# A change to a kernel

A Trainium2 kernel in raw Bass. Each change is traced through the code before it is run; then its result is given, and at the end why.

## The inputs

From the reference program:

~~~python
kernel_name = 'mk_early_fusion_embed_d1_tok_img256_r4_ad0d34'
~~~

The reference program's inputs, by name, type and shape:

~~~text
x: float32 [8, 64, 128, 128]
x_txt: int32 [8, 77]
itok_BS_0_4999: int32 [8, 77]
fside_BS_outcomes: float32 [8, 77]
fside_BS_delta_ts: float32 [8, 77]
L0_tok_W_q: float32 [64, 64]
L0_tok_W_k: float32 [64, 64]
L0_tok_W_v: float32 [64, 64]
L0_tok_W_o1: float32 [64, 16]
L0_tok_b_o1: float32 [16]
L0_tok_ln_g: float32 [16]
L0_tok_ln_b: float32 [16]
L0_tok_W_o2: float32 [16, 16]
L0_tok_b_o2: float32 [16]
L0_txt_h_qa: float32 [5000, 64]
L0_txt_h_v: float32 [2000, 64]
L0_txt_h_r: float32 [1250, 64]
L0_txt_E_type_w: float32 [3, 16]
L0_txt_W_o: float32 [1]
L0_txt_W_delta: float32 [1]
L0_txt_W_proj_w: float32 [64, 82]
L0_txt_W_proj_b: float32 [64]
L0_txt_ln_gamma: float32 [64]
L0_txt_ln_beta: float32 [64]
L0_attn_Wk: float32 [64, 64]
L0_attn_Wq: float32 [64, 64]
L0_attn_Wv: float32 [64, 64]
L0_attn_Wlr: float32 [64, 1]
L0_attn_blr: float32 [1]
L0_attn_Ws: float32 [2, 64, 64]
L0_attn_bs: float32 [2, 64]
L0_ffn_router_w1: float32 [64, 32]
L0_ffn_router_b1: float32 [32]
L0_ffn_router_w2: float32 [32, 6]
L0_ffn_router_b2: float32 [6]
L0_ffn_expert_w1: float32 [6, 64, 64]
L0_ffn_expert_b1: float32 [6, 64]
L0_ffn_expert_w2: float32 [6, 64, 64]
L0_ffn_expert_b2: float32 [6, 64]
L0_ffn_expert_w3: float32 [6, 64, 64]
L0_ffn_expert_b3: float32 [6, 64]
~~~

## The kernel

This version passes the check below. Parts that the changes do not touch are left out, as marked.

~~~python
from contextlib import ExitStack
import concourse.bass as bass
import numpy as np
from concourse import mybir
F32 = mybir.dt.float32
BF16 = mybir.dt.bfloat16
I32 = mybir.dt.int32
U32 = mybir.dt.uint32
ALU = mybir.AluOpType
ACT = mybir.ActivationFunctionType
AX = mybir.AxisListType.X
P = 128
IMAGES, C, H, W = 8, 64, 128, 128
GRID = H // 4
CHUNKS = 8
POINTS = 8
HEADS = 8
DH = C // HEADS
HID = C // 4
SLOTS = IMAGES + 1
GROUP = 3
COLS = CHUNKS * C
PAIRS = CHUNKS // 2
TXT_B, TXT_L = 8, 77
TXT_CHUNKS = 5
TXT_ROWS = 5000
TYPE_DIM = 16
CAT = C + TYPE_DIM + 3
EXPERTS = 6
RH = 32
EPAIRS = EXPERTS // 2
LR, WD, MAX_ALR = 0.001, 0.01, 0.1
LN_EPS = 1e-5
RING = 4
ROUT = 2 * EXPERTS
PRIME = 8
GELU_C, GELU_A = 0.7978845608028654, 0.044715
ROUND = 8388608.0
RSQRT_SEED = 1597463007.0
EARLY = [("ident", 128), ("wq2", 128), ("wo1", 2 * HID), ("wo2", 128), ("wk2", 128), ("wv2", 128),
         ("bo1", 128), ("lng", 128), ("lnb", 128), ("bo2", 128), ("refw", 32), ("refpx", 16)]
LATE = [("mk", 128), ("mv", 128), ("mlr", 128), ("mq", 128), ("mw1", 128), ("mw2", 128), ("mw2t", 128),
# ... lines 43 to 48 left out
def columns(entries):
    at, where = 0, {}
    for name, n in entries:
        where[name] = (at, n)
        at += n
    return where, at
def build(nc, x_pairs, x_ref, early, late, txt_idx, txt_table, type_table, out):
    with ExitStack() as ctx:
        def sb(name, shape, dt=F32):
            return ctx.enter_context(nc.sbuf_tensor(name, shape, dt))
        def bank(name):
            return ctx.enter_context(nc.psum_tensor(name, [P, 512], F32))
        sems = {}
        def sem(name):
            if name not in sems:
                sems[name] = ctx.enter_context(nc.semaphore(name))
            return sems[name]
        w_early = sb("w_early", [P, columns(EARLY)[1]])
        w_late = sb("w_late", [P, columns(LATE)[1]])
        def par(name, rows=P):
            tile, entries = (w_early, EARLY) if name in dict(EARLY) else (w_late, LATE)
            at, n = columns(entries)[0][name]
            return tile[0:rows, at:at + n]
        txt_i = sb("txt_i", [P, 2 * TXT_CHUNKS], I32)
        txt_row = sb("txt_row", [P, TXT_CHUNKS], I32)
        txt_cat = sb("txt_cat", [P, TXT_CHUNKS, CAT])
        xref = sb("xref", [P, 4, CHUNKS, C])
        xrefw = sb("xrefw", [P, 4, CHUNKS, C])
        qfT = sb("qfT", [P, COLS])
        qry_next = sb("qry_next", [P, COLS])
        qry = sb("qry", [P, COLS])
        oh = sb("oh", [P, 128])
        ot = sb("ot", [P, 128])
        otanh = sb("otanh", [P, 128])
        ogT = sb("ogT", [P, 128])
        refb = sb("refb", [P, CHUNKS, POINTS, 2])
        px = sb("px", [P, CHUNKS * POINTS, 2])
        corner = sb("corner", [P, CHUNKS * POINTS, 2])
        frac = sb("frac", [P, 2, CHUNKS * POINTS, 2])
        wts_next = sb("wts_next", [P, CHUNKS * POINTS, 2, 2])
        row_next = sb("row_next", [P, CHUNKS * POINTS])
        row_base = sb("row_base", [P, 1])
        row = sb("row", [P, CHUNKS * POINTS], I32)
        stat = sb("stat", [P, 8, CHUNKS])
        var = sb("var", [P, 2, CHUNKS])
        rstd = sb("rstd", [P, 2, CHUNKS])
        newton = sb("newton", [P, 2, CHUNKS])
        seed = sb("seed", [P, 2, CHUNKS], I32)
        gath = sb("gath", [P, RING, POINTS, 4 * C])
        gathw = sb("gathw", [P, 2, 4, POINTS * C])
        smpT = sb("smpT", [P, 2, 512])
        qk = sb("qk", [P, POINTS * C])
        score = sb("score", [P, 2, POINTS, HEADS])
        prob = sb("prob", [P, 2, POINTS, HEADS])
        av = sb("av", [P, POINTS * C])
        ha = sb("ha", [P, 4, HEADS])
        ho = sb("ho", [P, C])
        h_all = sb("h_all", [P, SLOTS + 1, COLS])
        q_all = sb("q_all", [P, SLOTS, COLS])
        T = {n: sb("t_" + n, [P, COLS]) for n in
             "u uT k0 sg1 s1 k1 d1 sg2 s2 d2 res lr dp dz2 dz1 k1t dz2t dz1t sq".split()}
# ... lines 110 to 116 left out
        npar = sb("npar", [P, 2 * C + 2])
        junk = sb("junk", [P, COLS])
        nw = sb("nw", [P, 2, 128])
        hnb = sb("hnb", [P, 2])
        hb = sb("hb", [P, 3])
        ring = gath[:, :, :, :].rearrange("p r a b -> p r (a b)")
        e1 = ring[:, 0, :].rearrange("p (k n) -> p k n", k=2)
        e2 = ring[:, 1:3, :].rearrange("p r n -> p (r n)")[:, 0:6 * COLS].rearrange("p (k x n) -> p k x n", k=3, x=2)
        e2r = ring[:, 3, :].rearrange("p (k x n) -> p k x n", k=2, x=2)
        rhT = sb("rhT", [P, 2, COLS // 2])
        NE = CHUNKS * EXPERTS
# ... lines 128 to 137 left out
        rout = sb("rout", [P, GROUP, NE])
        routT = xref[0:ROUT, :, :, :].rearrange("p k n c -> p (k n c)")[:, 0:GROUP * COLS].rearrange("p (k n) -> p k n", k=GROUP)
        spread = xrefw[:, 0:GROUP, :, :].rearrange("p k n c -> p k (n c)")
        shares = gathw[:, :, :, :].rearrange("p a (b x) n -> p (a b) x n", x=2)
        rout_out = nc.dram_tensor("rout_out", (SLOTS, ROUT, COLS), F32, kind="Internal").ap()
        b_smp = bank("b_smp")
        b_kv = ctx.enter_context(nc.psum_tensor("b_kv", [P, 2 * COLS], F32))
        b_k = b_kv[:, 0:COLS]
        b_v = [b_kv[:, COLS:2 * COLS], bank("b_v1")]
        b_w = bank("b_w")
        b_aux = [bank("b_aux0"), bank("b_aux1"), bank("b_aux2")]
        NW = CHUNKS * POINTS * 4
        wts = b_w[:, 0:NW].rearrange("p (n k) -> p n k", n=CHUNKS)
        refw = b_w[:, NW:NW + 32]
        params_in, txt_in, late_in, ready = sem("params_in"), sem("txt_in"), sem("late_in"), sem("ready")
        ref_in, ref_used = sem("ref_in"), sem("ref_used")
        gathered = [sem(f"gathered{k}") for k in range(RING)]
        txt_gathered, rows_txt = sem("txt_gathered"), sem("rows_txt")
        rows_a, rows_b = sem("rows_a"), sem("rows_b")
        issued_a, issued_b = sem("issued_a"), sem("issued_b")
        weighed, summed, smp_copied, kv_made = sem("weighed"), sem("summed"), sem("smp_copied"), sem("kv_made")
        scored, exped, attended = sem("scored"), sem("exped"), sem("attended")
        keys_read = sem("keys_read")
        qry_moved = sem("qry_moved")
        s_dve, s_act = sem("s_dve"), sem("s_act")
        def made(name):
            return sem("made_" + name)
        def read(name):
            return sem("read_" + name)
        AUX = ["grad", "qf", "off1", "qry", "u", "og", "k0", "off2", "z1", "v", "z2", "lr", "q", "hq", "k1t", "dk", "dz2t", "dz1t"]
        AUX_Q = [n for n in AUX if n in ("qf", "qry", "off1", "og", "off2")]
        AUX_B = ["grad", "u", "z1", "k0", "z2", "v", "lr", "q", "hq", "k1t", "dk", "dz2t", "dz1t"]
        bank_of = {n: b_aux[k % 3] for k, n in enumerate(AUX)}
        def user_before(name, order):
            k = order.index(name)
            same = [n for n in order if bank_of[n] is bank_of[name]]
            earlier = [n for n in same if order.index(n) < k]
            return (earlier[-1], True) if earlier else (same[-1], False)
        UNITS = EPAIRS * SLOTS
        ROUNDS = UNITS + 4
        BATCH = [[0], [1, 2], [3, 4, 5], [6, 7, 8]]
        BATCH_OF = {s: b for b, slots in enumerate(BATCH) for s in slots}
        SETS = 6
        e1_bank, e2_bank, y_bank = b_kv, [b_v[1], b_smp], b_aux[2]
        SHARES = 4
        PE_ROUNDS = {-1: ([("z1", 0), ("z1", 1), ("z1", 2), ("z2", 0), ("z1", 3), ("z1", 4), ("z2", 1), ("z2", 2), ("z1", 5), ("ce", 0), ("ce", 1), ("va", 0), ("z2", 3), ("ce", 2), ("va", 1), ("rb", 0), ("va", 2), ("rh", 0), ("z1", 6)], [], []),
# ... lines 184 to 200 left out
        ACT_ROUNDS = {-1: ([("g1", 0), ("g1", 1), ("g1", 2), ("g2", 0), ("g1", 3), ("g1", 4), ("g2", 1), ("g2", 2), ("g1", 5), ("sq", 0), ("uc", 0), ("sq", 1), ("uc", 1), ("g2", 3), ("sq", 2), ("uc", 2), ("rc", 0)], [], []),
# ... lines 202 to 219 left out
        DVE_ROUNDS = {-1: ([("s1", 0), ("k1", 0), ("s1", 1), ("h1", 0)], [], []),
# ... lines 221 to 234 left out
        CAUX = [x for t in sorted(PE_ROUNDS) for part in PE_ROUNDS[t] for x in part]
# ... lines 236 to 247 left out
        TH = [T[n] for n in ("sg1", "sg2", "lr", "s1", "s2", "d2")]
        ZB = [T[n] for n in ("k1", "dp", "dz2", "res", "dz1", "sq")]
        SI = [T[n] for n in ("u", "k0", "uT", "d1", "k1t", "dz2t")]
        def h_of(slot):
            return h_all[:, slot, :]
        def q_of(slot):
            return q_all[:, slot, :]
        def after(eng, event, n):
            if n > 0:
                eng.wait_ge(event, n)
        def phase3_sync(sp):
            def store(s):
                sp.wait_ge(y_done, s + 1)
                sp.dma_start(out[s], h_of(s)).then_inc(stored, 16)
            for t in range(UNITS):
                s, p = t // EPAIRS, t % EPAIRS
                if p == 0:
                    sp.wait_ge(rout_stored[s % GROUP], 16 * (s // GROUP + 1))
                for x in range(2):
                    after(sp, e2r_done[x], t - SHARES + 1)
                for b in range(2):
                    rows = slice(b * EXPERTS + 2 * p, b * EXPERTS + 2 * p + 2)
                    sp.dma_start(shares[b * C:(b + 1) * C, t % SHARES, :, :],
                                 rout_out[s, rows, :].unsqueeze(0).broadcast_to([C, 2, COLS])
                                 ).then_inc(shares_in[t % SHARES], 16)
                if p == EPAIRS - 1 and s > 0:
                    store(s - 1)
            store(SLOTS - 1)
            sp.wait_ge(stored, 16 * SLOTS)
        def phase23_tensor(pe, keep_busy):
            ident = par("ident")
# ... lines 279 to 287 left out
            def c1(name, s):
                n = s + 1
                at = CAUX.index((name, s))
                if at >= 2:
                    before, sb_ = CAUX[at - 2]
                    pe.wait_ge(u2_done if before == "rb" else cread(before), sb_ + 1)
                dst = cbank[(name, s)]
                if name == "z1":
                    last = pe.matmul(dst[:, :], nw[:, 0, :], q_of(s), start=True, stop=True)
                elif name == "z2":
                    pe.wait_ge(k1_done, n)
                    last = pe.matmul(dst[:, :], nw[:, 1, :], q_of(s), start=True, stop=True)
                elif name == "ce":
                    pe.wait_ge(h2_done, n)
                    last = pe.matmul(dst[:, :], par("centre"), h_of(s), start=True, stop=True)
                elif name == "va":
                    pe.wait_ge(square_done, n)
                    for j in range(PAIRS):
                        last = pe.matmul(dst[:, 2 * j:2 * j + 2], ZB[s % SETS][:, j * 128:(j + 1) * 128], par("average"),
                                         start=True, stop=True)
                elif name == "rb":
                    pe.wait_ge(rstd_done, n)
                    for j in range(PAIRS):
                        last = pe.transpose(dst[:, j * 128:(j + 1) * 128],
                                            spread[:, s - BATCH[BATCH_OF[s]][0], j * 128:(j + 1) * 128], ident)
                elif name == "rh":
                    pe.wait_ge(u2_done, n)
                    for b in range(2):
                        last = pe.matmul(dst[half[b], 0:COLS // 2], par("rw1"),
                                         q_of(s)[:, b * (COLS // 2):(b + 1) * (COLS // 2)], start=True, stop=True)
                elif name == "lg":
                    pe.wait_ge(cread("rh"), n)
                    for j in range(PAIRS // 2):
                        last = pe.matmul(dst[:, j * 24:(j + 1) * 24], rhT[:, s % 2, j * 128:(j + 1) * 128],
                                         par("rw2"), start=True, stop=True)
                elif name == "r3":
                    b = BATCH_OF[s]
                    pe.wait_ge(rout_done, b + 1)
                    for j in range(PAIRS):
                        last = pe.transpose(dst[0:ROUT, j * 128:(j + 1) * 128],
                                            rout[:, s - BATCH[b][0], j * ROUT:(j + 1) * ROUT], ident)
                last.then_inc(cmade(name), 1)
            def l1(t):
                s, p = t // EPAIRS, t % EPAIRS
                pe.wait_ge(u2_done, s + 1)
                after(pe, e1_done, t)
                for b in range(2):
                    last = pe.matmul(e1_bank[:, b * COLS:(b + 1) * COLS], par("ew1")[half[b], p * P:(p + 1) * P],
                                     q_of(s)[half[b], :], start=True, stop=True)
                last.then_inc(l1_made, 1)
            def l2(t, x):
                p = t % EPAIRS
                pe.wait_ge(e1_done, t + 1)
                after(pe, e2_done[x], t)
                for k in range(2):
                    b = k if x == 0 else 1 - k
                    last = pe.matmul(e2_bank[x][half[k], :], par("ew2")[half[x], p * C:(p + 1) * C],
                                     e1[half[x], t % 2, b * COLS:(b + 1) * COLS], start=True, stop=True)
                last.then_inc(l2_made[x], 1)
            def eb3(s):
                after(pe, y_done, s)
                pe.wait_ge(cread("r3"), s + 1)
                pe.matmul(y_bank[:, :], par("eb3", ROUT), routT[:, s % GROUP, :], start=True, stop=False,
                          skip_group_check=True).then_inc(sem("eb3_made"), 1)
            def l3(t, x):
# ... lines 353 to 359 left out
                for k in range(2):
                    last = pe.matmul(y_bank[half[k], :], par("ew3")[half[x], p * P + k * C:p * P + (k + 1) * C],
                                     e2r[half[x], t % 2, x ^ k, :], start=False,
                                     stop=(x == 1 and p == EPAIRS - 1), skip_group_check=True)
                last.then_inc(l3_half if x == 0 else l3_made, 1)
            def c1_part(t, part):
                for name, s in PE_ROUNDS.get(t, ([], [], []))[part]:
                    c1(name, s)
            c1_part(-1, 0)
# ... lines 369 to 376 left out
                if t < UNITS:
                    l1(t)
                if 1 <= t <= UNITS:
                    l2(t - 1, 0)
                if t >= 4:
                    l3(t - 4, 1)
                c1_part(t, 1)
                c1_part(t, 2)
        def phase3_scalar(act, copy):
            act.wait_ge(updated, 1)
            def c1(name, s):
                n = s + 1
                if name in ("g1", "g2"):
                    z, layer = ("z1", 0) if name == "g1" else ("z2", 1)
                    act.wait_ge(cmade(z), n)
                    if layer == 0:
                        after(act, u2_done, n - SETS)
                    act.activation(TH[s % SETS][:, :], cbank[(z, s)][:, :], ACT.Tanh, bias=hnb[:, layer:layer + 1], scale=0.5)
                    act.activation(ZB[s % SETS][:, :], cbank[(z, s)][:, :], ACT.Identity, bias=hnb[:, layer:layer + 1],
                                   scale=0.5).then_inc(cread(z), 1)
                if name == "sq":
                    act.wait_ge(cmade("ce"), n)
                    act.activation(ZB[s % SETS][:, :], cbank[("ce", s)][:, :], ACT.Square).then_inc(square_done, 1)
                if name == "uc":
                    copy(q_of(s), cbank[("ce", s)][:, :]).then_inc(cread("ce"), 1)
                if name == "rc":
                    act.wait_ge(cmade("rh"), n)
                    after(act, cmade("lg"), n - 2)
                    act.activation(rhT[:, s % 2, :], cbank[("rh", s)][:, 0:COLS // 2], ACT.Relu, bias=par("rb1")
                                   ).then_inc(cread("rh"), 1)
                if name == "rt":
                    act.wait_ge(cmade("r3"), n)
                    after(act, rout_stored[s % GROUP], 16 * (s // GROUP))
                    after(act, sem("eb3_made"), n - GROUP)
                    copy(routT[:, s % GROUP, :], cbank[("r3", s)][0:ROUT, :]).then_inc(cread("r3"), 1)
                    act.wait_ge(cread("r3"), n)
                    act.dma_start(rout_out[s], routT[:, s % GROUP, :]).then_inc(rout_stored[s % GROUP], 16)
            def routing(name, b):
                w = len(BATCH[b])
                if name == "ex":
                    act.wait_ge(shifted, b + 1)
                    act.activation(pe_[:, 0:w, :], lg[:, 0:w, :], ACT.Exp).then_inc(exp_done, 1)
                if name == "ga":
                    act.wait_ge(gap_done, b + 1)
                    act.activation(top[:, 5, 0:w * CHUNKS], top[:, 4, 0:w * CHUNKS], ACT.Exp).then_inc(gape_done, 1)
            def c1_part(t, part):
                for name, k in ACT_ROUNDS.get(t, ([], [], []))[part]:
                    (routing if name in ("ex", "ga") else c1)(name, k)
            c1_part(-1, 0)
            for t in range(ROUNDS):
                c1_part(t, 0)
                for x in (1, 0):
                    if 1 <= t <= UNITS:
                        u, e = t - 1, 2 * ((t - 1) % EPAIRS) + x
                        act.wait_ge(l2_made[x], u + 1)
                        after(act, e2r_done[x], u - 2)
                        act.activation(e2[:, u % 3, x, :], e2_bank[x][:, :], ACT.Relu,
                                       bias=par("eb2")[:, e:e + 1]).then_inc(e2_done[x], 1)
                    if x == 1 and t < UNITS:
                        act.wait_ge(l1_made, t + 1)
                        for y in range(2):
                            after(act, l2_made[y], t - 1)
                        act.activation(e1[:, t % 2, :], e1_bank[:, :], ACT.Relu,
                                       bias=par("eb1")[:, t % EPAIRS:t % EPAIRS + 1]).then_inc(e1_done, 1)
                    c1_part(t, 2 - x)
        def phase23_vector(dve, steps, step, sync, link, bc, chunked, rsqrt_of, add_bias_sums, add_grads):
            step(dve.memset(nw[:, :, :], 0.0))
            step(dve.tensor_scalar(npar[:, :], par("par"), 1.0 - LR * WD, None, ALU.mult))
# ... lines 445 to 469 left out
            def c1(name, s):
                n = s + 1
                k = s - BATCH[BATCH_OF[s]][0]
                th, zb, si = TH[s % SETS], ZB[s % SETS], SI[s % SETS]
                if name in ("s1", "s2"):
                    dve.wait_ge(cread("z1" if name == "s1" else "z2"), n)
                    if name == "s2":
                        dve.wait_ge(k1_done, n)
                        sync()
                    link(dve.scalar_tensor_tensor(si[:, :], th[:, :], 1.0, zb[:, :], ALU.add, ALU.mult))
                if name == "k1":
                    dve.tensor_tensor(q_of(s), q_of(s), si[:, :], ALU.add).then_inc(k1_done, 1)
                if name == "h1":
                    step(dve.tensor_tensor(h_of(s), h_of(s), si[:, :], ALU.add))
                if name == "h2":
                    sync()
                    dve.tensor_tensor(h_of(s), h_of(s), si[:, :], ALU.add).then_inc(h2_done, 1)
                if name == "ev":
                    dve.wait_ge(cmade("va"), n)
                    dve.tensor_scalar(cvar[:, k, :], cbank[("va", s)][:, 0:CHUNKS], LN_EPS, None, ALU.add
                                      ).then_inc(cread("va"), 1)
                if name == "u2":
                    dve.wait_ge(cmade("rb"), n)
                    dve.wait_ge(cread("ce"), n)
                    dve.tensor_tensor(q_of(s), q_of(s), cbank[("rb", s)][:, :], ALU.mult).then_inc(u2_done, 1)
                if name == "la":
                    dve.wait_ge(cmade("lg"), n)
                    pairs_of = lambda ap, order: ap.rearrange(f"p ({order} x) -> p j b x", b=2, j=2)
                    dve.tensor_tensor(pairs_of(lg[:, k, :], "b j"), pairs_of(cbank[("lg", s)][:, 0:NE], "j b"),
                                      pairs_of(par("rb2"), "b j"), ALU.add).then_inc(cread("lg"), 1)
            def routing(name, b):
# ... lines 501 to 504 left out
                def pick(which, best):
                    link(dve.tensor_reduce(best, v3(prb), AX, ALU.max))
                    link(dve.tensor_tensor(v3(key), v3(prb), bc(best, EXPERTS), ALU.is_equal))
                    link(dve.tensor_tensor(key[:, 0:w, :], key[:, 0:w, :],
                                           par("first").unsqueeze(1).broadcast_to([P, w, NE]), ALU.mult))
                    link(dve.tensor_reduce(tops(7), v3(key), AX, ALU.max))
                    link(dve.tensor_tensor(v3(hot[:, which, :, :]), v3(key), bc(tops(7), EXPERTS), ALU.is_equal))
# ... lines 512 to 521 left out
                if name == "sh":
                    dve.wait_ge(cread("lg"), BATCH[b][-1] + 1)
                    link(dve.tensor_reduce(tops(0), v3(lg), AX, ALU.max))
                    dve.tensor_tensor(v3(lg), v3(lg), bc(tops(0), EXPERTS), ALU.subtract).then_inc(shifted, 1)
                if name == "be":
                    dve.wait_ge(exp_done, b + 1)
# ... lines 528 to 553 left out
            def c1_part(t, part):
                for name, k in DVE_ROUNDS.get(t, ([], [], []))[part]:
                    (routing if name in ("ns", "sh", "be", "se", "we") else c1)(name, k)
# ... lines 557 to 575 left out
        def _(sp):
            sp.dma_start(w_early[:, :], early).then_inc(params_in, 16)
            sp.dma_start(xref[:, :, :, :].rearrange("p k n c -> p (k n c)"), x_ref[0]).then_inc(ref_in, 16)
            sp.dma_start(txt_i[:, :], txt_idx).then_inc(txt_in, 16)
            sp.dma_start(w_late[:, :], late).then_inc(late_in, 16)
            for s in ([ref_used, rows_a, rows_b, issued_a, issued_b, weighed, summed, smp_copied, kv_made,
                       qry_moved] + [made(n) for n in AUX] + [read(n) for n in AUX]
                      + [sem(n) for n in ("hidden_done", "gelu_square", "gelu_arg", "gelu_tanh", "gelu_done", "mean_done", "var_done", "rstd_done",
                                          "normed", "sg1_done", "sg2_done", "dz2_done", "dz1_done")]):
                sp.sem_inc(s, PRIME)
            for s in (keys_read, scored, exped, sem("bias_summed")):
                sp.sem_inc(s, PRIME - 1)
            sp.sem_inc(attended, PRIME - 2)
            with sp.Fori(0, IMAGES) as i:
                sp.wait_ge(ref_used, i + (PRIME + 1))
                sp.dma_start(xref[:, :, :, :].rearrange("p k n c -> p (k n c)"),
                             x_ref[bass.ds(i + 1, 1)].rearrange("a p n -> (a p) n")).then_inc(ref_in, 16)
            phase3_sync(sp)
        @block.gpsimd
        def _(pool):
            def gather(dst, table, index, done, index_used=None):
                pool.indirect_dma_start(dst, None, table, bass.IndirectOffsetOnAxis(ap=index.bitcast(U32), axis=0),
                                        engine_sem=index_used).then_inc(done, 16)
            pool.wait_ge(txt_in, 16)
            pool.wait_ge(rows_txt, 1)
            for j in range(TXT_CHUNKS):
                gather(txt_cat[:, j, 0:C], txt_table, txt_row[:, j:j + 1], txt_gathered)
                gather(txt_cat[:, j, C:C + TYPE_DIM], type_table, txt_i[:, j:j + 1], txt_gathered)
            with pool.Fori(0, IMAGES) as i:
                for c in range(CHUNKS):
                    if c == 0:
                        pool.wait_ge(rows_a, i + (PRIME + 1))
                    if c == CHUNKS // 2:
                        pool.wait_ge(rows_b, i + (PRIME + 1))
                    pool.wait_ge(weighed, i * CHUNKS + (PRIME + c - RING + 1))
                    pool.sem_inc(sem("slots_taken"), 1)
                    for n in range(POINTS):
                        k = c * POINTS + n
                        used = {(3, 7): issued_a, (7, 7): issued_b}.get((c, n))
                        gather(gath[:, c % RING, n, :], x_pairs, row[:, k:k + 1], gathered[c % RING], used)
        @block.tensor
        def _(pe):
            ident = par("ident")
            def transpose4(dst, src, width=128):
                for j in range(PAIRS):
                    last = pe.transpose(dst[:, j * 128:(j + 1) * 128], src[:, j * width:j * width + 128], ident)
                return last
            def bank_free(name, order, now, before):
                user, same_turn = user_before(name, order)
                if same_turn:
                    pe.wait_ge(read(user), now(user))
                elif before is not None:
                    pe.wait_ge(read(user), before(user))
            def points_stage(name, order, now, before):
                def mm(dst, lhsT, rhs, **kw):
                    return pe.matmul(dst, lhsT, rhs, start=True, stop=True, **kw)
                bank_free(name, order, now, before)
                dst = bank_of[name]
                if name == "qf":
                    pe.wait_ge(ref_used, now("ref"))
                    for j in range(PAIRS):
                        for k in range(4):
# ... lines 638 to 656 left out
                def mm(w, src):
                    return pe.matmul(dst[:, :], w, src[:, :], start=True, stop=True)
# ... lines 659 to 716 left out
            def keep_busy(n):
                for _ in range(n):
                    pe.matmul(b_smp[:, 0:256], ident, par("gmask"), start=True, stop=True)
# ... lines 720 to 743 left out
            with pe.Fori(0, IMAGES) as i:
                def now(name):
                    ahead = name in AUX_Q or name in ("ref", "g")
                    return i + (PRIME + (2 if ahead else 1))
                def before(name):
                    return i + PRIME
                def sum_corners(c):
                    pe.wait_ge(weighed, i * CHUNKS + (PRIME + c + 1))
                    pe.wait_ge(smp_copied, i * CHUNKS + (PRIME + c))
                    for j in range(PAIRS):
                        for k in range(4):
                            last = pe.matmul(b_smp[:, j * 128:(j + 1) * 128],
                                             gathw[:, c % 2, k, j * 128:(j + 1) * 128], ident,
                                             is_transpose=True, start=(k == 0), stop=(k == 3))
                    last.then_inc(summed, 1)
                def keys_values(c):
                    pe.wait_ge(smp_copied, i * CHUNKS + (PRIME + c + 1))
                    pe.wait_ge(keys_read, i * CHUNKS + (PRIME + c))
                    pe.wait_ge(attended, i * CHUNKS + (PRIME + c - 1))
                    for j in range(PAIRS):
                        cols = slice(j * 128, (j + 1) * 128)
                        pe.matmul(b_k[:, cols], smpT[:, c % 2, cols], par("wk2"), start=True, stop=True)
                        last = pe.matmul(b_v[c % 2][:, cols], smpT[:, c % 2, cols], par("wv2"), start=True, stop=True)
                    last.then_inc(kv_made, 1)
                FIRST = {7: ["dk"]}
                EARLIER = {1: ["qf"], 3: ["u"], 4: ["off2", "z1"], 7: ["dz2t"]}
                LATER = {1: ["off1", "qry"], 3: ["og", "k0"], 4: ["v"], 5: ["z2", "lr", "q"], 6: ["hq", "k1t"],
# ... lines 771 to 784 left out
            gradients(PRIME + IMAGES, AUX, last_now, last_before)
            pe.wait_ge(smp_copied, PRIME + IMAGES * CHUNKS)
            for name in AUX_B[1:]:
                keep_busy({"u": 19, "z1": 2, "z2": 3, "dk": 4, "dz1t": 2}.get(name, 0))
# ... lines 789 to 792 left out
        def _(act):
            chain = [0]
            def link(ins):
                chain[0] += 1
                ins.then_inc(s_act, 1)
                act.wait_ge(s_act, chain[0])
            def copy(dst, src):
                return act.activation(dst, src, ACT.Identity)
            def sigmoid(sg, src, half_bias):
                link(act.activation(sg, src, ACT.Tanh, bias=half_bias, scale=0.5))
                return act.activation(sg, sg, ACT.Copy, bias=0.5, scale=0.5)
            def moved(dst, name, now):
                act.wait_ge(made(name), now(name))
                copy(dst, bank_of[name][:, 0:dst.shape[1]]).then_inc(read(name), 1)
            def squares(slot_ap, now):
                act.wait_ge(sem("mean_done"), now("m"))
                act.sem_inc(sem("squares_started"), 1)
                for c in range(CHUNKS):
                    ins = act.activation(junk[:, c * C:(c + 1) * C], slot_ap[:, c * C:(c + 1) * C], ACT.Square,
                                         bias=stat[:, 1, c:c + 1], accum_out=var[:, 0, c:c + 1])
                ins.then_inc(sem("var_done"), 1)
            def means(slot_ap, n):
                act.wait_ge(attended, n)
                act.sem_inc(sem("means_started"), 1)
                for c in range(CHUNKS):
                    ins = act.activation(T["sq"][:, c * C:(c + 1) * C], slot_ap[:, c * C:(c + 1) * C], ACT.Copy,
                                         scale=-1.0 / C, accum_out=stat[:, 1, c:c + 1])
                ins.then_inc(sem("mean_done"), 1)
            def normalise(dst, src, n):
                act.wait_ge(sem("rstd_done"), n)
                act.sem_inc(sem("normalise_started"), 1)
                for c in range(CHUNKS):
                    ins = act.activation(dst[:, c * C:(c + 1) * C], src[:, c * C:(c + 1) * C], ACT.Identity,
                                         bias=stat[:, 3, c:c + 1], scale=rstd[:, 0, c:c + 1])
                ins.then_inc(sem("normed"), 1)
# ... lines 828 to 888 left out
            with act.Fori(0, IMAGES) as i:
                act.sem_clear(s_act)
                chain[0] = 0
                def now(name):
                    if name == "attended":
                        return i * CHUNKS + PRIME
                    return i + (PRIME + (2 if name in AUX_Q or name == "a" else 1))
                EARLIER = {2: ["squares"], 3: ["square", "normalise", "gelu"], 4: ["k0"], 6: ["sg2", "lr", "q"], 7: ["hq", "k1t"]}
                LATER = {0: ["bias_sums"], 1: ["qf", "means", "qry"], 3: ["u", "og"], 4: ["sg1"], 7: ["dz2t", "dz1t"]}
                def parts(names):
                    for part in names:
                        if part in ("qf", "qry", "square", "gelu", "og"):
                            points_part(part, now)
                        else:
                            mlp_part(part, now, h_all[:, bass.ds(i + 1, 1), :].rearrange("p a n -> p (a n)"),
                                     q_all[:, bass.ds(i, 1), :].rearrange("p a n -> p (a n)"),
                                     h_all[:, bass.ds(i, 1), :].rearrange("p a n -> p (a n)"))
# ... lines 906 to 922 left out
            chain[0] = 0
            act.wait_ge(scored, IMAGES * CHUNKS + PRIME)
            act.activation(prob[:, 1, :, :], score[:, 1, :, :], ACT.Exp, scale=DH ** -0.5).then_inc(exped, 1)
            last_now = lambda name: PRIME + IMAGES + 1
            mlp_part("bias_sums", None, None, None, None)
            act.wait_ge(sem("mean_done"), PRIME + IMAGES + 1)
            act.activation(T["sq"][:, :], T["u"][:, :], ACT.Square).then_inc(sem("var_done"), 1)
            for part in ("u", "sg1", "k0", "sg2", "lr", "q", "hq", "k1t", "dz2t", "dz1t", "bias_sums"):
# ... lines 931 to 933 left out
        def _(dve):
            steps = [0]
            def step(ins):
                steps[0] += 1
                ins.then_inc(s_dve, 1)
                return steps[0]
            def sync():
                dve.wait_ge(s_dve, steps[0])
            def link(ins):
                step(ins)
                sync()
            def bc(ap, n):
                return ap.unsqueeze(len(ap.shape)).broadcast_to(list(ap.shape) + [n])
            def chunked(ap):
                return ap.rearrange("p (n c) -> p n c", n=CHUNKS)
            def rsqrt_of(*tiles, first=True, newtons=3):
                v, y, t, s = (x[:, :, :].rearrange("p a n -> p (a n)") for x in tiles)
                if first:
                    link(dve.tensor_scalar(s, v.bitcast(I32), 1, None, ALU.logical_shift_right))
                    link(dve.tensor_scalar(y.bitcast(I32), s, -1.0, RSQRT_SEED, ALU.mult, ALU.add))
                for _ in range(newtons):
                    link(dve.scalar_tensor_tensor(t, y, -0.5, v, ALU.mult, ALU.mult))
                    link(dve.tensor_tensor(t, t, y, ALU.mult))
                    link(dve.scalar_tensor_tensor(y, t, 1.5, y, ALU.add, ALU.mult))
            def rsqrt():
                rsqrt_of(var, rstd, newton, seed)
            def rsqrt_tokens(n):
                dve.wait_ge(sem("var_done"), n)
                link(dve.tensor_scalar(var[:, 0, :], var[:, 0, :], 1.0 / C, LN_EPS, ALU.mult, ALU.add))
                rsqrt()
                dve.tensor_tensor(stat[:, 3, :], stat[:, 1, :], rstd[:, 0, :], ALU.mult).then_inc(sem("rstd_done"), 1)
            def weigh_reference(now):
                dve.tensor_tensor(xrefw[:, :, :, :].rearrange("p k n c -> p (k n) c"),
                                  xref[:, :, :, :].rearrange("p k n c -> p (k n) c"),
                                  bc(refw, C), ALU.mult).then_inc(ref_used, 1)
            def points_round(r, now, tokens):
                if r == 2:
# ... lines 971 to 1014 left out
            def rows_live(half, now):
                cols = slice(half * 32, half * 32 + 32)
                dve.tensor_scalar(row[:, cols], row_next[:, cols], row_base[:, 0:1], None, ALU.add
                                  ).then_inc((rows_a, rows_b)[half], 1)
            def add_bias_sums(n):
                dve.wait_ge(sem("bias_summed"), n)
                step(dve.tensor_tensor(grad[:, 256:258], grad[:, 256:258], bias_sums[:, :], ALU.add))
            def add_grads(n):
                dve.wait_ge(made("grad"), n)
                dve.wait_ge(read("grad"), n - 1)
                dve.tensor_tensor(grad[:, 0:256], grad[:, 0:256], bank_of["grad"][:, 0:256], ALU.add
                                  ).then_inc(read("grad"), 1)
# ... lines 1027 to 1060 left out
            def scores_and_attention(r, base, dst):
# ... lines 1062 to 1088 left out
                dve.tensor_tensor(dst[:, a * C:(a + 1) * C].rearrange("p (h d) -> p h d", d=DH),
                                  ho[:, :].rearrange("p (h d) -> p h d", d=DH),
                                  bc(ha[:, 2, :], DH), ALU.mult).then_inc(attended, 1)
                if r <= CHUNKS:
                    dve.wait_ge(s_dve, largest)
# ... lines 1094 to 1118 left out
            sync()
            dve.wait_ge(ref_in, 16)
            weigh_reference(first)
            bo2 = par("bo2").rearrange("p (n m a) -> p n m a", n=CHUNKS, a=2)
# ... lines 1123 to 1130 left out
            rows_live(1, None)
            dve.wait_ge(rows_b, PRIME + 1)
            link(dve.tensor_scalar(row_base[:, :], row_base[:, :], float(H * W), None, ALU.add))
            step(dve.tensor_copy(wts[:, :, :].rearrange("p n k -> p (n k)"),
# ... lines 1135 to 1147 left out
            link(dve.tensor_scalar(stat[:, 1, 0:nt], stat[:, 0, 0:nt], -1.0 / C, None, ALU.mult))
            dve.tensor_tensor(tx, proj, bc(stat[:, 1, 0:nt], C), ALU.add).then_inc(read("txt_p"), 1)
            dve.wait_ge(read("txt_p"), 1)
            link(dve.tensor_tensor(ty, tx, tx, ALU.mult))
            link(dve.tensor_reduce(var[:, 0, 0:nt], ty, AX, ALU.add))
            link(dve.tensor_scalar(var[:, 0, :], var[:, 0, :], 1.0 / C, LN_EPS, ALU.mult, ALU.add))
            rsqrt()
            link(dve.tensor_tensor(tx, tx, bc(rstd[:, 0, 0:nt], C), ALU.mult))
            link(dve.tensor_tensor(tx, tx, par("txtg").unsqueeze(1).broadcast_to([P, nt, C]), ALU.mult))
            link(dve.tensor_tensor(h_all[:, 1, 0:nt * C].rearrange("p (n c) -> p n c", n=nt), tx,
                                   par("txtb").unsqueeze(1).broadcast_to([P, nt, C]), ALU.add))
            with dve.Fori(0, IMAGES) as i:
                dve.sem_clear(s_dve)
                steps[0] = 0
                ahead = AUX_Q + ["t", "a", "g", "ref"]
                now = lambda name: i + (PRIME + (2 if name in ahead else 1))
                slot = lambda k: h_all[:, bass.ds(k + 1, 1), :].rearrange("p a n -> p (a n)")
                def weigh(c):
                    if c < RING:
                        dve.wait_ge(gathered[c], i * (2 * 16 * POINTS) + 16 * POINTS)
                    else:
                        dve.wait_ge(gathered[c % RING], i * (2 * 16 * POINTS) + 2 * 16 * POINTS)
                    dve.wait_ge(summed, i * CHUNKS + (PRIME + c - 1))
                    dve.tensor_tensor(gathw[:, c % 2, :, :].rearrange("p k (n c) -> p n k c", n=POINTS),
                                      gath[:, c % RING, :, :].rearrange("p n (k c) -> p n k c", k=4),
                                      bc(wts[:, c, :].rearrange("p (n k) -> p n k", k=4), C), ALU.mult
                                      ).then_inc(weighed, 1)
                for r in range(CHUNKS):
                    weigh(r)
                    if r == 3:
                        points_round("gelu_arg", now, None)
                    if r == 1:
                        dve.wait_ge(qry_moved, i + (PRIME + 1))
                    scores_and_attention(r, i * CHUNKS + PRIME, slot(i) if r < 2 else slot(i + 1))
                    if r == 1:
                        add_bias_sums(i + PRIME)
                        add_grads(i + (PRIME + 1))
                    if r == 0:
                        dve.wait_ge(ref_in, i * 16 + 32)
                        dve.wait_ge(made("qf"), i + (PRIME + 1))
                        weigh_reference(now)
                    if r < 7:
                        mlp_round(r, now, slot(i))
                    points_round(r, now, i + (PRIME + 1))
                    if r == 4:
                        dve.wait_ge(issued_a, i + (PRIME + 1))
                        sync()
                        rows_live(0, now)
                    if r == 7:
                        step(dve.tensor_copy(wts[:, :, :].rearrange("p n k -> p (n k)"),
                                             wts_next[:, :, :, :].rearrange("p n a b -> p (n a b)")))
                        dve.wait_ge(issued_b, i + (PRIME + 1))
                        rows_live(1, now)
                        dve.wait_ge(rows_b, i + (PRIME + 2))
                        step(dve.tensor_scalar(row_base[:, :], row_base[:, :], float(H * W), None, ALU.add))
                        mlp_round(r, now, slot(i))
                sync()
            dve.sem_clear(s_dve)
            steps[0] = 0
            for r in range(CHUNKS, CHUNKS + 2):
                scores_and_attention(r, (IMAGES - 1) * CHUNKS + PRIME, h_all[:, SLOTS, :])
            dve.wait_ge(attended, IMAGES * CHUNKS + PRIME)
            last_now = lambda name: PRIME + IMAGES + 1
            add_bias_sums(PRIME + IMAGES)
            link(dve.tensor_reduce(stat[:, 0, :], chunked(h_all[:, SLOTS, :]), AX, ALU.add))
            link(dve.tensor_scalar(stat[:, 1, :], stat[:, 0, :], -1.0 / C, None, ALU.mult))
            add_grads(PRIME + IMAGES + 1)
            dve.tensor_tensor(chunked(T["u"][:, :]), chunked(h_all[:, SLOTS, :]), bc(stat[:, 1, :], C), ALU.add
                              ).then_inc(sem("mean_done"), 1)
            dve.wait_ge(sem("var_done"), PRIME + IMAGES + 1)
            link(dve.tensor_reduce(var[:, 0, :], chunked(T["sq"][:, :]), AX, ALU.add))
            link(dve.tensor_scalar(var[:, 0, :], var[:, 0, :], 1.0 / C, LN_EPS, ALU.mult, ALU.add))
            rsqrt()
            dve.tensor_tensor(chunked(T["u"][:, :]), chunked(T["u"][:, :]), bc(rstd[:, 0, :], C), ALU.mult
                              ).then_inc(sem("normed"), 1)
            for r in range(5, 8):
                mlp_round(r, last_now, h_all[:, SLOTS, :])
            phase23_vector(dve, steps, step, sync, link, bc, chunked, rsqrt_of, add_bias_sums, add_grads)
def blocks(ms):
    out = np.zeros((sum(m.shape[0] for m in ms), sum(m.shape[1] for m in ms)), np.float32)
    r = c = 0
    for m in ms:
        out[r:r + m.shape[0], c:c + m.shape[1]] = m
        r, c = r + m.shape[0], c + m.shape[1]
    return out
def kernel(**inputs):
# ... lines 1234 to 1240 left out
    def rows(v, n=P):
        return np.broadcast_to(v.reshape(1, -1), (n, v.size))
    def pack(entries, parts):
        where, total = columns(entries)
        out = np.zeros((P, total), np.float32)
        for name, m in parts.items():
            at, n = where[name]
            assert m.shape[1] == n, (name, m.shape, n)
            out[:m.shape[0], at:at + n] = m
        return out
    x = a["x"].transpose(0, 2, 3, 1)
    below = np.concatenate([x[:, 1:], np.zeros_like(x[:, :1])], axis=1)
    x_pairs = np.ascontiguousarray(np.stack([x, below], axis=3)).reshape(IMAGES * H * W, 2 * C)
    n = np.arange(P * CHUNKS).reshape(P, CHUNKS)
    grid = (np.linspace(-1.0, 1.0, GRID).astype(np.float32) + np.float32(1)) * np.float32(0.5) * np.float32(W - 1)
    rx, ry = grid[n % GRID], grid[n // GRID]
    x0 = np.clip(np.floor(rx), 0, W - 2).astype(np.int64)
    y0 = np.clip(np.floor(ry), 0, H - 2).astype(np.int64)
    fx, fy = rx - x0, ry - y0
    refw = np.stack([wx * wy for wx in (1 - fx, fx) for wy in (1 - fy, fy)], axis=1)
    corners = np.stack([x[:, y0 + dy, x0 + dx] for dx in (0, 1) for dy in (0, 1)], axis=2)
    x_ref = np.concatenate([corners, np.zeros_like(corners[:1])]).reshape(IMAGES + 1, P, 4 * COLS)
    eye = np.eye(P, dtype=np.float32)
    early = pack(EARLY, {
        "ident": eye, "wq2": blocks([tok["W_q"].T] * 2), "wo1": blocks([tok["W_o1"]] * 2),
        "wo2": blocks([tok["W_o2"]] * CHUNKS), "wk2": blocks([tok["W_k"].T] * 2), "wv2": blocks([tok["W_v"].T] * 2),
        "bo1": rows(np.tile(tok["b_o1"], CHUNKS)), "lng": rows(np.tile(tok["ln_g"], CHUNKS)),
        "lnb": rows(np.tile(tok["ln_b"], CHUNKS)), "bo2": rows(np.tile(tok["b_o2"], CHUNKS)),
        "refw": refw.reshape(P, 32), "refpx": np.stack([rx, ry], axis=2).reshape(P, 16)})
    def per_token(v):
        flat = v.reshape(-1)
        return np.concatenate([flat, np.zeros(P * TXT_CHUNKS - flat.size, flat.dtype)]).reshape(P, TXT_CHUNKS)
    chunk = np.arange(CHUNKS)[None]
    live = (chunk < TXT_CHUNKS) & (np.arange(P)[:, None] * TXT_CHUNKS + chunk < TXT_B * TXT_L)
    live = live.reshape(P, PAIRS, 2).transpose(2, 1, 0).reshape(2, 1, COLS)
    lossw = np.broadcast_to(live, (2, C, COLS)).reshape(P, COLS) * np.float32(MAX_ALR / C)
    half = np.kron(np.eye(2), np.ones((C, C)))
    experts = range(EXPERTS)
# ... lines 1279 to 1283 left out
    w1, w2, w3 = ffn["expert_w1"], ffn["expert_w2"], ffn["expert_w3"]
    col = lambda v: v.reshape(-1, 1)
    late = pack(LATE, {
        "mk": blocks([mem["Wk"]] * 2), "mv": blocks([mem["Wv"]] * 2), "mq": blocks([mem["Wq"]] * 2),
        "mlr": blocks([np.broadcast_to(mem["Wlr"], (C, C))] * 2),
        "mw1": blocks([mem["Ws"][0]] * 2), "mw2": blocks([mem["Ws"][1]] * 2), "mw2t": blocks([mem["Ws"][1].T] * 2),
        "mkrep": np.tile(mem["Wk"], (1, 2)),
        "par": np.tile(np.concatenate([mem["Ws"][0], mem["Ws"][1], col(mem["bs"][0]), col(mem["bs"][1])], axis=1), (2, 1)),
        "blr": rows(mem["blr"]), "stack": np.tile(np.eye(C, dtype=np.float32), (2, 2)),
        "gmask": np.tile(half.astype(np.float32), (1, 2)), "lossw": lossw,
        "rw1": blocks([ffn["router_w1"]] * 2), "rb1": col(np.tile(ffn["router_b1"], 4)),
        "rw2": blocks([ffn["router_w2"]] * 4), "rb2": rows(np.tile(ffn["router_b2"], CHUNKS)),
        "first": rows(np.tile(np.arange(EXPERTS, 0, -1).astype(np.float32), CHUNKS)),
        "ew1": np.tile(np.concatenate([w1[e] for e in experts], axis=1), (2, 1)),
        "eb1": ffn["expert_b1"].reshape(EPAIRS, P).T,
        "ew2": np.concatenate([w2[2 * p:2 * p + 2].reshape(P, C) for p in pairs], axis=1),
        "eb2": np.tile(ffn["expert_b2"].T, (2, 1)),
# ... lines 1301 to 1316 left out
    args = [nc.dram_tensor(k, v.shape, mybir.dt.from_np(v.dtype), kind="ExternalInput").ap() for k, v in arrays.items()]
    args.append(nc.dram_tensor("tokens_out", (SLOTS, P, COLS), F32, kind="ExternalOutput").ap())
# ... lines 1319 to 1323 left out
    return np.concatenate([image, text], axis=1)
~~~

## The check

Each version is built for the chip and then run in the instruction-level simulator with its race detector on. The run must end, and the outputs must be finite and agree with the reference within bounds. A version can fail by a data race, a semaphore race, a deadlock, NaN or inf, wrong values, a read of memory that it has not written, or a refusal by the build. The simulator fills memory that was never written with NaN and refuses most reads of bytes that still belong to an earlier tile.

## Change 1, to the kernel above

~~~diff
--- before.py
+++ after.py
@@ -95,6 +95,7 @@
         newton = sb("newton", [P, 2, CHUNKS])
         seed = sb("seed", [P, 2, CHUNKS], I32)
         gath = sb("gath", [P, RING, POINTS, 4 * C])
+        own = sb("own", [P, 4 * C])
         gathw = sb("gathw", [P, 2, 4, POINTS * C])
         smpT = sb("smpT", [P, 2, 512])
         qk = sb("qk", [P, POINTS * C])
@@ -153,6 +154,7 @@
         ref_in, ref_used = sem("ref_in"), sem("ref_used")
         gathered = [sem(f"gathered{k}") for k in range(RING)]
         txt_gathered, rows_txt = sem("txt_gathered"), sem("rows_txt")
+        own_in, own_issued = sem("own_in"), sem("own_issued")
         rows_a, rows_b = sem("rows_a"), sem("rows_b")
         issued_a, issued_b = sem("issued_a"), sem("issued_b")
         weighed, summed, smp_copied, kv_made = sem("weighed"), sem("summed"), sem("smp_copied"), sem("kv_made")
@@ -383,6 +385,8 @@
                 c1_part(t, 1)
                 c1_part(t, 2)
         def phase3_scalar(act, copy):
+            act.wait_ge(ref_in, 16 * (IMAGES + 2))
+            act.sem_inc(sem("xref_free"), 1)
             act.wait_ge(updated, 1)
             def c1(name, s):
                 n = s + 1
@@ -586,10 +590,25 @@
             for s in (keys_read, scored, exped, sem("bias_summed")):
                 sp.sem_inc(s, PRIME - 1)
             sp.sem_inc(attended, PRIME - 2)
+            def fetch_own(k):
+                at = sp.value_load(row[k:k + 1, CHUNKS * POINTS - 1:CHUNKS * POINTS], min_val=0,
+                                   max_val=IMAGES * H * W - 2)
+                return sp.dma_start(own[k:k + 1, :], x_pairs[bass.ds(at, 2), :].rearrange("(a r) c -> a (r c)", a=1)
+                                    ).then_inc(own_in, 16)
+            sp.wait_ge(ref_used, PRIME + 1)
+            sp.dma_start(xref[:, :, :, :].rearrange("p k n c -> p (k n c)"), x_ref[1]).then_inc(ref_in, 16)
             with sp.Fori(0, IMAGES) as i:
-                sp.wait_ge(ref_used, i + (PRIME + 1))
+                sp.wait_ge(rows_b, i + (PRIME + 1))
+                sp.wait_ge(weighed, i * CHUNKS + PRIME)
+                sp.sem_inc(sem("own_started"), 1)
+                for k in range(P // 2):
+                    fetch_own(k)
+                sp.wait_ge(ref_used, i + (PRIME + 2))
                 sp.dma_start(xref[:, :, :, :].rearrange("p k n c -> p (k n c)"),
-                             x_ref[bass.ds(i + 1, 1)].rearrange("a p n -> (a p) n")).then_inc(ref_in, 16)
+                             x_ref[bass.ds(i + 2, 1)].rearrange("a p n -> (a p) n")).then_inc(ref_in, 16)
+                for k in range(P // 2, P):
+                    fetch_own(k)
+                sp.sem_inc(own_issued, 1)
             phase3_sync(sp)
         @block.gpsimd
         def _(pool):
@@ -609,9 +628,9 @@
                         pool.wait_ge(rows_b, i + (PRIME + 1))
                     pool.wait_ge(weighed, i * CHUNKS + (PRIME + c - RING + 1))
                     pool.sem_inc(sem("slots_taken"), 1)
-                    for n in range(POINTS):
+                    for n in range(POINTS - 1 if c == CHUNKS - 1 else POINTS):
                         k = c * POINTS + n
-                        used = {(3, 7): issued_a, (7, 7): issued_b}.get((c, n))
+                        used = {(3, 7): issued_a, (7, 6): issued_b}.get((c, n))
                         gather(gath[:, c % RING, n, :], x_pairs, row[:, k:k + 1], gathered[c % RING], used)
         @block.tensor
         def _(pe):
@@ -1163,14 +1182,21 @@
                 now = lambda name: i + (PRIME + (2 if name in ahead else 1))
                 slot = lambda k: h_all[:, bass.ds(k + 1, 1), :].rearrange("p a n -> p (a n)")
                 def weigh(c):
-                    if c < RING:
+                    mine = POINTS - 1 if c == CHUNKS - 1 else POINTS
+                    if c % RING == RING - 1:
+                        dve.wait_ge(gathered[c % RING], i * (16 * (2 * POINTS - 1)) + 16 * (POINTS if c < RING else 2 * POINTS - 1))
+                    elif c < RING:
                         dve.wait_ge(gathered[c], i * (2 * 16 * POINTS) + 16 * POINTS)
                     else:
                         dve.wait_ge(gathered[c % RING], i * (2 * 16 * POINTS) + 2 * 16 * POINTS)
                     dve.wait_ge(summed, i * CHUNKS + (PRIME + c - 1))
-                    dve.tensor_tensor(gathw[:, c % 2, :, :].rearrange("p k (n c) -> p n k c", n=POINTS),
-                                      gath[:, c % RING, :, :].rearrange("p n (k c) -> p n k c", k=4),
-                                      bc(wts[:, c, :].rearrange("p (n k) -> p n k", k=4), C), ALU.mult
+                    if mine < POINTS:
+                        dve.wait_ge(own_in, i * (16 * P) + 16 * P)
+                        dve.tensor_tensor(gathw[:, c % 2, :, mine * C:], own[:, :].rearrange("p (k c) -> p k c", k=4),
+                                          bc(wts[:, c, 4 * mine:4 * mine + 4], C), ALU.mult)
+                    dve.tensor_tensor(gathw[:, c % 2, :, 0:mine * C].rearrange("p k (n c) -> p n k c", n=mine),
+                                      gath[:, c % RING, 0:mine, :].rearrange("p n (k c) -> p n k c", k=4),
+                                      bc(wts[:, c, 0:4 * mine].rearrange("p (n k) -> p n k", k=4), C), ALU.mult
                                       ).then_inc(weighed, 1)
                 for r in range(CHUNKS):
                     weigh(r)
@@ -1197,6 +1223,7 @@
                         step(dve.tensor_copy(wts[:, :, :].rearrange("p n k -> p (n k)"),
                                              wts_next[:, :, :, :].rearrange("p n a b -> p (n a b)")))
                         dve.wait_ge(issued_b, i + (PRIME + 1))
+                        dve.wait_ge(own_issued, i + 1)
                         rows_live(1, now)
                         dve.wait_ge(rows_b, i + (PRIME + 2))
                         step(dve.tensor_scalar(row_base[:, :], row_base[:, :], float(H * W), None, ALU.add))
@@ -1259,7 +1286,7 @@
     fx, fy = rx - x0, ry - y0
     refw = np.stack([wx * wy for wx in (1 - fx, fx) for wy in (1 - fy, fy)], axis=1)
     corners = np.stack([x[:, y0 + dy, x0 + dx] for dx in (0, 1) for dy in (0, 1)], axis=2)
-    x_ref = np.concatenate([corners, np.zeros_like(corners[:1])]).reshape(IMAGES + 1, P, 4 * COLS)
+    x_ref = np.concatenate([corners, np.zeros_like(corners[:2])]).reshape(IMAGES + 2, P, 4 * COLS)
     eye = np.eye(P, dtype=np.float32)
     early = pack(EARLY, {
         "ident": eye, "wq2": blocks([tok["W_q"].T] * 2), "wo1": blocks([tok["W_o1"]] * 2),
~~~

### Trace

1. The diff, hunk by hunk.
 - New SBUF tile `own` [128, 256] F32 (1 KiB per partition).
 - New semaphores `own_in`, `own_issued`; later `own_started`, `xref_free`.
 - `phase3_scalar`: ACT waits `ref_in` >= 160, then a marker increment.
 - SP: `fetch_own(k)` loads an index from `row[k, 63]` and copies two `x_pairs` rows into `own[k]`. One `x_ref` load is hoisted. The loop waits on `rows_b` and `weighed`, fetches 64, loads `x_ref[i+2]`, fetches 64, increments `own_issued`.
 - Pool: chunk 7 gathers 7 points; `issued_b` moves to (7, 6).
 - DVE `weigh`: new counts for `gathered[3]`, a second multiply from `own`, narrower slices.
 - DVE, r == 7: waits `own_issued` before `rows_live(1)`.
 - Host: `x_ref` gets 10 slabs.

2. Gather counts. `gathered[3]` serves c=3 (8 gathers, 128) and c=7 (7 gathers, 112), so 240 per image. The waits are `i * 240 + 128` and `i * 240 + 240`: i=0 gives 128 and 240, i=3 gives 848 and 960, i=7 gives 1808 and 1920. Rings 0 to 2 keep 256 per image. Can c=7 increments satisfy the c=3 wait? Pool issues c=7 after `weighed` >= 8i+12, which DVE posts in weigh(3), past its c=3 wait. Closed.

3. Does `own` hold what the missing gather fetched? The gather destination is 256 elements from a table with 128 per row, so it takes rows `at` and `at+1`. `x_pairs[bass.ds(at, 2), :]` flattened to [1, 256] is the same, laid out as (dx, dy, c). The split `(k c)` gives k = 2*dx+dy, the order used for `gath`. The weights are `wts[:, 7, 28:32]`, point 7. The output is `gathw[:, 1, :, 448:512]`, shape [128, 4, 64], matching both inputs. The other multiply covers columns 0:448, points 0 to 6, weights 0:28. Together they fill all 512 columns.
 Operand rules: `wts` is the only PSUM input; the other input and the output are SBUF, legal for VectorE. The index bound is 131070, and 131070+2 = 131072 = 8*128*128 rows, inside the table.

4. Is `row[:, 63]` valid when SP loads it? `rows_live(1)` writes columns 32:64 and increments `rows_b`. Priming 8 plus the first call gives 9, and SP waits for i+9: 9 at i=0, 12 at i=3, 16 at i=7. The first value is posted before the loop and each later one at the end of the preceding image, so the loads see image i's rows. The row set computed at i=7 for a ninth image is never fetched.
 Overwrite: DVE waits `own_issued` >= i+1 before `rows_live(1)`, and SP increments that after all 128 loads. The loaded value sits in a register that the copy's address needs, and load and increment share one sequencer stream. `rows_live(0)` at r == 4 touches columns 0:32 only. Pool reads columns 32 to 62 in chunks 4 to 7, and DVE has waited for the full `gathered` counts of those gathers in weigh(4) to weigh(7) before `rows_live(1)`; `issued_b` is on (7, 6), k=62, now the last gather. Closed on both readers.

5. Is `own` complete when read? All 128 copies share `own_in`, so a partial count would prove nothing. The Trainium skill's DMA page warns that copies sharing a semaphore can fill each other's count and that only the full increment shows landed data. The wait is `i * 2048 + 2048`, exactly everything issued up to image i: 2048, then 8192 at i=3, 16384 at i=7. Image i+1's copies cannot contribute, because SP first waits `weighed` >= 8(i+1)+8, which follows DVE's weigh(7) of image i. The full total is required, so completion order among the copies is irrelevant.

6. Can next image's copies overwrite `own` under the multiply? The `own` multiply carries no increment; the following multiply posts `weighed` = 8i+16. The PSUM page of the Trainium skill calls VectorE's queue strict FIFO, and an increment on an engine instruction fires at its completion. The `own` multiply stands ahead of it. The printed ACT code leans on the same engine order, with increments only on the last of eight activations in `squares`. No result of the first multiply is read by the second and their outputs are disjoint, so no same-engine read-after-write appears. PE reads `gathw` after `weighed`; the `summed` wait precedes both writes. Closed.

7. Reference loads. The hoisted load waits `ref_used` >= 9 and fills slab 1. In image i SP waits i+10 and loads slab i+2. DVE in image i waits `ref_in` >= 16i+32: i=0 needs slabs 0 and 1; i=7 needs 144, slab 8, loaded in SP's image 6. DVE then posts `ref_used` i+10, so `xref` is read before being refilled, and only one load is in flight. The last load takes slab 9 of 10, zeros.

8. That last load is new: no DVE wait consumes it. `routT` aliases `xref[0:12]`. ACT writes `routT` in "rt"; before that it waits `ref_in` >= 16*10 = 160. The loads total 1+1+8 = 10, so 160 is reachable and final. PE reads `routT` after `cread("r3")`, and ACT stores it after the same. Both follow the gate. The omitted alias lines may hold another view of `xref`; the printed ones show only this view.

9. Deadlock? SP in image i stops at `ref_used` i+10, posted by DVE at r == 0. For that DVE needs `ref_in` 16i+32 (already issued by SP's previous image or the hoist), `made("qf")` and weigh(0) on gathers. None needs `own`. The first `own` wait is at r == 7, after SP has been freed. `own_issued` comes from the same SP stretch. SP's next trip needs `rows_b` i+10, which DVE posts after `own_issued`. No cycle. Phase 3 on SP starts after its loop, with nothing upstream waiting.

10. Ring slot (3, 7) is left with chunk 3's data at c=7, but weigh(7) reads `0:mine`. No stale read.

11. Resources. Growth is 1 KiB per partition; the total cannot be formed because declarations are left out, and the printed large tiles stay well below 208 KiB. Four more semaphores join a set whose full count is hidden. Whether 128 `value_load` calls in one body strain SP registers is not stated by the Trainium skill.

12. Weighing. No printed line yields a race, a cycle or a wrong index. The left-out bodies of `points_part` and `mlp_part` do not touch `own`. The riskiest access is the SP copy into `own` against DVE's unmarked multiply, closed by `sp.wait_ge(weighed, i * CHUNKS + PRIME)`; next is the unread last `xref` load, closed by `act.wait_ge(ref_in, 16 * (IMAGES + 2))`. Residual risk is a build limit on registers or a hidden alias. The forecast is a pass.

Verdict before the run: it passes the check (chance of passing: 77 in 100).

### Result

The version passed the check. It also gave the right result on a Trainium2 chip.

## Why change 1 passed

A near version failed with a data race:

~~~text
RaceCondition: Single-core race (core 0)
WRITE(xref) without proper synchronization with prior op WRITE(xref) that updates ref_in to 160, but this WRITE only waited on ref_in >= 144. The prior op is SDMA packets on HWDGE queue of SP (qSPDynamicHW) engines 0,1,2,3,4,5,6,7,8,9,10,11,12,13,14,15 (#972 on engine 0).
Prior Instruction I-1040 :  SP DMACopy out=[dt.float32@xref_set:[[2048, 128], [1, 2048]], R64[SP_bcreg0_lo:SP_bcreg0_hi]] in=[dt.float32@x_ref_set:R[SP_tmp_1038][[2048, 128], [1, 2048]], R64[SP_bcreg0_lo:SP_bcreg0_hi]] queue=qSPDynamicHW mode=Copy oob_is_err=True cce_op=AluOpType.bypass single_packet=False ant_dge_precooked=True  update:S[ref_in]+=16
[cut]
~~~

From that version to this one:

~~~diff
--- before.py
+++ after.py
@@ -386,4 +386,6 @@
                 c1_part(t, 2)
         def phase3_scalar(act, copy):
+            act.wait_ge(ref_in, 16 * (IMAGES + 2))
+            act.sem_inc(sem("xref_free"), 1)
             act.wait_ge(updated, 1)
             def c1(name, s):
@@ -599,4 +601,5 @@
                 sp.wait_ge(rows_b, i + (PRIME + 1))
                 sp.wait_ge(weighed, i * CHUNKS + PRIME)
+                sp.sem_inc(sem("own_started"), 1)
                 for k in range(P // 2):
                     fetch_own(k)
~~~

The place most likely to break was the end of the reference pipeline. SP now loads one slab ahead: slab 0, slab 1, then `x_ref[bass.ds(i + 2, 1)]` for eight images. That is 10 loads, so `ref_in` ends at 160.

DVE's last wait, `dve.wait_ge(ref_in, i * 16 + 32)` at i = 7, needs only 144. No DVE wait covers the tenth load. `routT` is a view of `xref[0:ROUT, ...]`, and ACT writes it in "rt". The new line `act.wait_ge(ref_in, 16 * (IMAGES + 2))` waits for exactly 160 before anything in `phase3_scalar`.

The near version lacked that line. Its message names the prior write as an SP copy into `xref` that raises `ref_in` to 160, against a write that had waited only for 144. The later writer is not named in the printed part; it is likely ACT's copy into `routT`. The near version also lacked the `own_started` increment, to which the message does not point.

Before the change there were nine loads, and DVE's wait for 144 covered the last. The rule comes from the code and the message; the Trainium skill's DMA page agrees that only the full increment shows landed data.

The trace in hindsight. Step 8 decided it: it found that no DVE wait consumes the tenth load, saw `routT` over `xref`, and counted 1+1+8 = 10 loads against the wait for 160. Step 12 ranked this access only second, behind `own`, whose guards also hold on recount: 128 copies give 2048 per image, and `weighed` reaches 8i+16 after weigh(7).



Step 8 left possible further views of `xref` in omitted lines open, and step 11 left register strain from 128 `value_load` calls and the hidden semaphore count open. The build and the check now settle these for this version, and the right result on the chip supports it there. Removing the `weighed` or `own_issued` waits was not run.

To carry over. When a loop's loads are moved one iteration ahead, count the loads against the last consumer's wait. If the final load has no reader, check that whatever reuses its buffer, aliases included, waits for the full count.
